# Vector order in the expert-pair pipeline, and the final combine of choice rows on the tensor engine

A Trainium2 kernel in raw Bass, reviewed for correctness before it was run.

## The reference

~~~python
import numpy as np
import jax
import jax.numpy as jnp
def _softmax(x, axis=-1):
    return jax.nn.softmax(x, axis=axis)
def _gelu(x):
    return jax.nn.gelu(x, approximate=True)
def _silu(x):
    return jax.nn.silu(x)
def _sigmoid(x):
    return jax.nn.sigmoid(x)
def _layernorm(x, axis=-1, eps=1e-05):
    m = jnp.mean(x, axis=axis, keepdims=True)
    v = jnp.var(x, axis=axis, keepdims=True)
    return (x - m) / jnp.sqrt(v + eps)
def _scatter_add(tgt, idx, src, axis=0):
    return tgt.at[idx].add(src)
def _segment_sum(src, seg, n):
    return jax.ops.segment_sum(src, seg, n)
kernel_name = 'mk_seq_postln_d1_jaxref_r8_47a452'
def setup_inputs(seed: int=0):
    np.random.seed(seed)
    _w = jnp.asarray
    def _L0_attn_setup():
        import jax, jax.numpy as jnp
        import numpy as np
        B, L, HID = (2, 512, 256)
        H, D = (16, HID // 16)
        C = 64
        LOWR = 16
        GLN = 16.0
        EPS = 1e-05
        def _gla_forward(x, Wq, Wk, Wv, Wg1, Wg2, bg2, Wgate, norm_w, Wo):
            Bx, Lx, _ = x.shape
            NC = Lx // C
            scale = D ** (-0.5)
            def heads(y):
                return y.reshape(Bx, Lx, H, D).transpose(0, 2, 1, 3)
            q = heads(x @ Wq)
            k = heads(x @ Wk)
            v = heads(x @ Wv)
            gk = heads(jax.nn.log_sigmoid(x @ Wg1 @ Wg2 + bg2) / GLN)
            def chunked(y):
                return y.reshape(Bx, H, NC, C, D).transpose(2, 0, 1, 3, 4)
            qc, kc, vc = (chunked(q), chunked(k), chunked(v))
            Gc = jnp.cumsum(chunked(gk), axis=3)
            tril = jnp.tril(jnp.ones((C, C), bool))
            S0 = jnp.zeros((Bx, H, D, D), jnp.float32)
            def step(S, inp):
                Q, K, V, G = inp
                Gbase = G[:, :, 0]
                qg = Q * scale * jnp.exp(G)
                o_inter = jnp.einsum('bhld,bhdv->bhlv', qg, S)
                Qh = Q * jnp.exp(G - Gbase[:, :, None]) * scale
                Kh = K * jnp.exp(Gbase[:, :, None] - G)
                A = jnp.einsum('bhld,bhsd->bhls', Qh, Kh)
                A = jnp.where(tril, A, 0.0)
                o_intra = jnp.einsum('bhls,bhsv->bhlv', A, V)
                glast = G[:, :, -1]
                Ks = K * jnp.exp(glast[:, :, None] - G)
                S_new = S * jnp.exp(glast)[..., None] + jnp.einsum('bhld,bhlv->bhdv', Ks, V)
                return (S_new, o_inter + o_intra)
            S_final, o_chunks = jax.lax.scan(step, S0, (qc, kc, vc, Gc))
            o = o_chunks.transpose(1, 3, 0, 2, 4).reshape(Bx, Lx, H, D)
            o = o_chunks.transpose(1, 2, 0, 3, 4).reshape(Bx, H, Lx, D).transpose(0, 2, 1, 3)
            o = o * jax.lax.rsqrt(jnp.mean(o * o, axis=-1, keepdims=True) + EPS) * norm_w
            o = o.reshape(Bx, Lx, HID)
            g = x @ Wgate
            o = o * (g * jax.nn.sigmoid(g))
            return (o @ Wo, S_final)
        def _reference_tuple_inner(x, Wq, Wk, Wv, Wg1, Wg2, bg2, Wgate, norm_w, Wo):
            return _gla_forward(x, Wq, Wk, Wv, Wg1, Wg2, bg2, Wgate, norm_w, Wo)
        key = jax.random.key(seed)
        ks = jax.random.split(key, 10)
        s = lambda fan_in: 1.0 / np.sqrt(fan_in)
        return {'x': jax.random.normal(ks[0], (B, L, HID), jnp.float32), 'Wq': jax.random.normal(ks[1], (HID, HID), jnp.float32) * s(HID), 'Wk': jax.random.normal(ks[2], (HID, HID), jnp.float32) * s(HID), 'Wv': jax.random.normal(ks[3], (HID, HID), jnp.float32) * s(HID), 'Wg1': jax.random.normal(ks[4], (HID, LOWR), jnp.float32) * s(HID), 'Wg2': jax.random.normal(ks[5], (LOWR, HID), jnp.float32) * s(LOWR), 'bg2': jax.random.normal(ks[6], (HID,), jnp.float32) * 0.1, 'Wgate': jax.random.normal(ks[7], (HID, HID), jnp.float32) * s(HID), 'norm_w': jnp.ones((D,), jnp.float32), 'Wo': jax.random.normal(ks[8], (HID, HID), jnp.float32) * s(HID)}
    _L0_attn_in = _L0_attn_setup()
    def _L0_ffn_setup():
        import jax, jax.numpy as jnp
        import numpy as np
        E = 64
        K = 6
        CAP = 64
        SCALE = 1.0
        H = 256
        I = 96
        SI = I * 2
        B, S = (2, 128)
        def _moe(x, gate_w, gate_up_proj, down_proj, shared_gate_w, shared_up_w, shared_down_w):
            b, s, h = x.shape
            T = b * s
            xf = x.reshape(T, h)
            scores = jax.nn.softmax(xf @ gate_w.T, axis=-1)
            topk_w, topk_idx = jax.lax.top_k(scores, K)
            topk_w = topk_w * SCALE
            flat_e = topk_idx.reshape(-1)
            order = jnp.argsort(flat_e)
            sorted_e = flat_e[order]
            sorted_tok = (order // K).astype(jnp.int32)
            sorted_w = topk_w.reshape(-1)[order]
            counts = jnp.zeros((E,), jnp.int32).at[flat_e].add(1)
            offsets = jnp.cumsum(counts) - counts
            pos = jnp.arange(T * K, dtype=jnp.int32) - offsets[sorted_e]
            buf_tok = jnp.full((E, CAP), T, jnp.int32).at[sorted_e, pos].set(sorted_tok, mode='drop')
            buf_w = jnp.zeros((E, CAP), x.dtype).at[sorted_e, pos].set(sorted_w, mode='drop')
            xp = jnp.concatenate([xf, jnp.zeros((1, h), x.dtype)], axis=0)
            gx = xp[buf_tok]
            gu = jnp.einsum('ech,ehi->eci', gx, gate_up_proj)
            g, u = jnp.split(gu, 2, axis=-1)
            hid = jax.nn.silu(g) * u
            eo = jnp.einsum('eci,eih->ech', hid, down_proj) * buf_w[..., None]
            routed = jnp.zeros((T + 1, h), x.dtype).at[buf_tok.reshape(-1)].add(eo.reshape(-1, h))[:T]
            shared = jax.nn.silu(xf @ shared_gate_w.T) * (xf @ shared_up_w.T) @ shared_down_w.T
            return (routed + shared).reshape(b, s, h)
        key = jax.random.key(seed)
        ks = jax.random.split(key, 7)
        x = jax.random.normal(ks[0], (B, S, H), jnp.float32)
        gate_w = jax.random.normal(ks[1], (E, H), jnp.float32) * 0.02
        gate_up_proj = jax.random.normal(ks[2], (E, H, 2 * I), jnp.float32) * 0.02
        down_proj = jax.random.normal(ks[3], (E, I, H), jnp.float32) * 0.02
        shared_gate_w = jax.random.normal(ks[4], (SI, H), jnp.float32) * 0.02
        shared_up_w = jax.random.normal(ks[5], (SI, H), jnp.float32) * 0.02
        shared_down_w = jax.random.normal(ks[6], (H, SI), jnp.float32) * 0.02
        return dict(x=x, gate_w=gate_w, gate_up_proj=gate_up_proj, down_proj=down_proj, shared_gate_w=shared_gate_w, shared_up_w=shared_up_w, shared_down_w=shared_down_w)
    _L0_ffn_in = _L0_ffn_setup()
    _d = {'L0_attn_x': _L0_attn_in['x'], 'L0_attn_Wq': _L0_attn_in['Wq'], 'L0_attn_Wk': _L0_attn_in['Wk'], 'L0_attn_Wv': _L0_attn_in['Wv'], 'L0_attn_Wg1': _L0_attn_in['Wg1'], 'L0_attn_Wg2': _L0_attn_in['Wg2'], 'L0_attn_bg2': _L0_attn_in['bg2'], 'L0_attn_Wgate': _L0_attn_in['Wgate'], 'L0_attn_norm_w': _L0_attn_in['norm_w'], 'L0_attn_Wo': _L0_attn_in['Wo'], 'L0_ffn_gate_w': _L0_ffn_in['gate_w'], 'L0_ffn_gate_up_proj': _L0_ffn_in['gate_up_proj'], 'L0_ffn_down_proj': _L0_ffn_in['down_proj'], 'L0_ffn_shared_gate_w': _L0_ffn_in['shared_gate_w'], 'L0_ffn_shared_up_w': _L0_ffn_in['shared_up_w'], 'L0_ffn_shared_down_w': _L0_ffn_in['shared_down_w']}
    _x0 = _d['L0_attn_x']
    _d['L0_attn_x'] = jax.random.normal(jax.random.fold_in(jax.random.key(seed), 1), (2, 512, 256), dtype=_x0.dtype)
    del _x0
    return _d
def reference(L0_attn_x, L0_attn_Wq, L0_attn_Wk, L0_attn_Wv, L0_attn_Wg1, L0_attn_Wg2, L0_attn_bg2, L0_attn_Wgate, L0_attn_norm_w, L0_attn_Wo, L0_ffn_gate_w, L0_ffn_gate_up_proj, L0_ffn_down_proj, L0_ffn_shared_gate_w, L0_ffn_shared_up_w, L0_ffn_shared_down_w):
    def _L0_attn_ref(x, Wq, Wk, Wv, Wg1, Wg2, bg2, Wgate, norm_w, Wo):
        import jax, jax.numpy as jnp
        import numpy as np
        B, L, HID = (2, 512, 256)
        H, D = (16, HID // 16)
        C = 64
        LOWR = 16
        GLN = 16.0
        EPS = 1e-05
        def _gla_forward(x, Wq, Wk, Wv, Wg1, Wg2, bg2, Wgate, norm_w, Wo):
            Bx, Lx, _ = x.shape
            NC = Lx // C
            scale = D ** (-0.5)
            def heads(y):
                return y.reshape(Bx, Lx, H, D).transpose(0, 2, 1, 3)
            q = heads(x @ Wq)
            k = heads(x @ Wk)
            v = heads(x @ Wv)
            gk = heads(jax.nn.log_sigmoid(x @ Wg1 @ Wg2 + bg2) / GLN)
            def chunked(y):
                return y.reshape(Bx, H, NC, C, D).transpose(2, 0, 1, 3, 4)
            qc, kc, vc = (chunked(q), chunked(k), chunked(v))
            Gc = jnp.cumsum(chunked(gk), axis=3)
            tril = jnp.tril(jnp.ones((C, C), bool))
            S0 = jnp.zeros((Bx, H, D, D), jnp.float32)
            def step(S, inp):
                Q, K, V, G = inp
                Gbase = G[:, :, 0]
                qg = Q * scale * jnp.exp(G)
                o_inter = jnp.einsum('bhld,bhdv->bhlv', qg, S)
                Qh = Q * jnp.exp(G - Gbase[:, :, None]) * scale
                Kh = K * jnp.exp(Gbase[:, :, None] - G)
                A = jnp.einsum('bhld,bhsd->bhls', Qh, Kh)
                A = jnp.where(tril, A, 0.0)
                o_intra = jnp.einsum('bhls,bhsv->bhlv', A, V)
                glast = G[:, :, -1]
                Ks = K * jnp.exp(glast[:, :, None] - G)
                S_new = S * jnp.exp(glast)[..., None] + jnp.einsum('bhld,bhlv->bhdv', Ks, V)
                return (S_new, o_inter + o_intra)
            S_final, o_chunks = jax.lax.scan(step, S0, (qc, kc, vc, Gc))
            o = o_chunks.transpose(1, 3, 0, 2, 4).reshape(Bx, Lx, H, D)
            o = o_chunks.transpose(1, 2, 0, 3, 4).reshape(Bx, H, Lx, D).transpose(0, 2, 1, 3)
            o = o * jax.lax.rsqrt(jnp.mean(o * o, axis=-1, keepdims=True) + EPS) * norm_w
            o = o.reshape(Bx, Lx, HID)
            g = x @ Wgate
            o = o * (g * jax.nn.sigmoid(g))
            return (o @ Wo, S_final)
        def _reference_tuple_inner(x, Wq, Wk, Wv, Wg1, Wg2, bg2, Wgate, norm_w, Wo):
            return _gla_forward(x, Wq, Wk, Wv, Wg1, Wg2, bg2, Wgate, norm_w, Wo)
        return _reference_tuple_inner(x, Wq, Wk, Wv, Wg1, Wg2, bg2, Wgate, norm_w, Wo)[0]
    def _L0_ffn_ref(x, gate_w, gate_up_proj, down_proj, shared_gate_w, shared_up_w, shared_down_w):
        import jax, jax.numpy as jnp
        import numpy as np
        E = 64
        K = 6
        CAP = 64
        SCALE = 1.0
        H = 256
        I = 96
        SI = I * 2
        B, S = (2, 128)
        def _moe(x, gate_w, gate_up_proj, down_proj, shared_gate_w, shared_up_w, shared_down_w):
            b, s, h = x.shape
            T = b * s
            xf = x.reshape(T, h)
            scores = jax.nn.softmax(xf @ gate_w.T, axis=-1)
            topk_w, topk_idx = jax.lax.top_k(scores, K)
            topk_w = topk_w * SCALE
            flat_e = topk_idx.reshape(-1)
            order = jnp.argsort(flat_e)
            sorted_e = flat_e[order]
            sorted_tok = (order // K).astype(jnp.int32)
            sorted_w = topk_w.reshape(-1)[order]
            counts = jnp.zeros((E,), jnp.int32).at[flat_e].add(1)
            offsets = jnp.cumsum(counts) - counts
            pos = jnp.arange(T * K, dtype=jnp.int32) - offsets[sorted_e]
            buf_tok = jnp.full((E, CAP), T, jnp.int32).at[sorted_e, pos].set(sorted_tok, mode='drop')
            buf_w = jnp.zeros((E, CAP), x.dtype).at[sorted_e, pos].set(sorted_w, mode='drop')
            xp = jnp.concatenate([xf, jnp.zeros((1, h), x.dtype)], axis=0)
            gx = xp[buf_tok]
            gu = jnp.einsum('ech,ehi->eci', gx, gate_up_proj)
            g, u = jnp.split(gu, 2, axis=-1)
            hid = jax.nn.silu(g) * u
            eo = jnp.einsum('eci,eih->ech', hid, down_proj) * buf_w[..., None]
            routed = jnp.zeros((T + 1, h), x.dtype).at[buf_tok.reshape(-1)].add(eo.reshape(-1, h))[:T]
            shared = jax.nn.silu(xf @ shared_gate_w.T) * (xf @ shared_up_w.T) @ shared_down_w.T
            return (routed + shared).reshape(b, s, h)
        return _moe(x, gate_w, gate_up_proj, down_proj, shared_gate_w, shared_up_w, shared_down_w)
    x = L0_attn_x
    x = _layernorm(x + _L0_attn_ref(x, L0_attn_Wq, L0_attn_Wk, L0_attn_Wv, L0_attn_Wg1, L0_attn_Wg2, L0_attn_bg2, L0_attn_Wgate, L0_attn_norm_w, L0_attn_Wo), axis=-1)
    x = _layernorm(x + _L0_ffn_ref(x, L0_ffn_gate_w, L0_ffn_gate_up_proj, L0_ffn_down_proj, L0_ffn_shared_gate_w, L0_ffn_shared_up_w, L0_ffn_shared_down_w), axis=-1)
    return x
_drawn_inputs = setup_inputs
def setup_inputs(seed=0):
    import zlib
    import numpy as np
    out = dict(_drawn_inputs(seed))
    spreads = {'L0_attn_norm_w': (1.0, 0.2)}
    factors = {'L0_ffn_gate_w': 8.0,
     'L0_ffn_gate_up_proj': 8.0,
     'L0_ffn_down_proj': 8.0,
     'L0_ffn_shared_gate_w': 3.925,
     'L0_ffn_shared_up_w': 3.885,
     'L0_ffn_shared_down_w': 3.876}
    for name, (base, spread) in spreads.items():
        noise = np.random.default_rng([zlib.crc32(name.encode()), seed]).standard_normal(out[name].shape)
        drawn = base * np.exp(spread * noise) if base else spread * noise
        out[name] = jnp.asarray(drawn.astype(out[name].dtype))
    for name, factor in factors.items():
        out[name] = (out[name] * factor).astype(out[name].dtype)
    return out
~~~

## The kernel before

This version passed the check below.

Parts that the change does not touch are left out, as marked.

~~~python
from contextlib import ExitStack
import numpy as np
import concourse.bass as bass
import concourse.mybir as mybir
F32 = mybir.dt.float32
U32 = mybir.dt.uint32
I32 = mybir.dt.int32
ALU = mybir.AluOpType
ACT = mybir.ActivationFunctionType
AX = mybir.AxisListType
P = 128
B, L, HID = 2, 512, 256
T = B * L
NT = T // P
TPB = L // P
KC = HID // P
H, D = 16, 16
C = 64
LOWR = 16
GLN = 16.0
EPS = 1e-5
E, K, CAP = 64, 6, 64
I = 96
SI = 192
SM = SI // I
NP = E // 2
ROW = HID + 3 * K
WCOL, ICOL, DCOL = HID, HID + K, HID + 2 * K
NOWHERE = 8192
RING = 12
GXR = 6
HEAD, TAIL = 4, 6
RING_FIRST, RING_END = HEAD - 2, NP - TAIL + 1
FIRST = RING_FIRST + RING
EXTRA = NP - RING_END
C_ID, C_BLK, C_TRI, C_ONE, C_CAUS, C_SCAN, C_EI, C_D, C_ECOL, C_PAR, C_EPS, C_END = np.cumsum(
# ... lines 37 to 59 left out
def build(nc, consts, x, Wq, Wk, Wv, Wg1, Wg2, bg2, Wgate, norm_w, Wo, gate_w, gup, down, sg_w, su_w, sd_w, out):
    slots = nc.dram_tensor("slot_rows", [E * CAP, ROW], F32, kind="Internal").ap()
    parts = nc.dram_tensor("choice_rows", [T * K, HID], F32, kind="Internal").ap()
    x_rows = x.rearrange("b (t p) h -> (b t) p h", p=P)
    out_rows = out.rearrange("b (t p) h -> (b t) p h", p=P)
    with ExitStack() as ctx:
        def sb(name, shape, dt=F32):
            return ctx.enter_context(nc.sbuf_tensor(name, shape, dt))
        def ps(name, shape):
            return ctx.enter_context(nc.psum_tensor(name, shape, F32))
        def sem(name):
            return ctx.enter_context(nc.semaphore(name))
# ... lines 72 to 81 left out
        cst = sb("cst", [P, C_END])
        ident, blk, tri, ones = (cst[:, a:a + P] for a in (C_ID, C_BLK, C_TRI, C_ONE))
        caus = cst[:, C_CAUS:C_CAUS + C].bitcast(I32)
        scan_keep = cst[:, C_SCAN:C_SCAN + KC * P]
# ... lines 86 to 116 left out
        EQ = sb("EQ", [P, KC * P])
        EK = sb("EK", [P, KC * P])
# ... lines 119 to 165 left out
        gxT = Sst[:, 0:2, :]
        sg = Sst[:, 2, 0:2 * I].rearrange("p (a n) -> p a n", a=2)
        hid = Sst[:, 3, 0:2 * I].rearrange("p (a n) -> p a n", a=2)
        hidT = Sst[0:I, 4, :].rearrange("p (a t) -> p a t", a=2)
        junk = sb("junk", [P, K])
        wsel = sb("wsel", [P, GXR])
# ... lines 172 to 175 left out
        sh_h = [sb(f"sh_h{b}", [I, SM, P]) for b in range(2)]
        base = x1_all
        cin = [wgu_r[:, 2 * m:2 * m + 2, :, :].rearrange("p a b n -> p (a b n)") for m in range(NT)]
        half_sum = [x1T_all[:, b * K // 2:(b + 1) * K // 2, :].rearrange("p a n -> p (a n)") for b in range(2)]
        bnf = sb("bnf", [P, 6])
        mvf = sb("mvf", [P, 2])
        vf_ln = sb("vf_ln", [P, 1])
        rstdf = sb("rstdf", [P, 1])
        res = [Sst[:, m, :] for m in range(NT)]
        tA, tB, QK, VO, PX, X7 = (ps(n, [P, 512]) for n in ("tA", "tB", "QK", "VO", "PX", "X7"))
        SC = ps("SC", [P, 4, 4 * C])
        SCb = SC[:, :, :].rearrange("p (b u) n -> p b (u n)", b=2)
        OG = VO
        XTb, GUb, DNb = (tA, tB), (QK, VO), (PX, X7)
        HTb = (SC[:, 0, :], SC[:, 2, :])
        SHb = (QK, tB)
        SDb = CSb = (SC[:, 0, :], SC[:, 2, :])
        s = {}
        for n in ("ident cst w_low w_val w_gate w_qk w_out raw nw xall fill zero pre prefilled wo_ready low1 "
                  "rawT rawE xTp xT lowp low Vp V zp qk absd expd lnd gk Dc ex ab kh qh kbd khTp Kt sc am fc Pp T0 T1 U "
                  "og sq sigm qbd ms msl rs sgt on of oTp oT Wop y mv vs vl rst x1 x1Tp x1T x1c x1Tc lgp lg mx ix nmx es idx oh "
                  "sel wr cum acc pm pos sf slot xrow rec "
                  "xtp xt gu sig hid hTp hT dn ev wd dsel dest "
                  "sgp sil shh sdp base hsum csp bnf mvf vfl rsf res").split():
            s[n] = sem("s_" + n)
        d_xin = [sem(f"d_xin{b}") for b in range(2)]
        d_scat = [sem(f"d_scat{b}") for b in range(2)]
        d_w = [sem(f"d_w{k}") for k in range(FIRST + EXTRA)]
        d_gx = [sem(f"d_gx{k}") for k in range(GXR)]
        d_put = [sem(f"d_put{k}") for k in range(GXR)]
        d_cin = [sem(f"d_cin{m}") for m in range(NT)]
        d_out = sem("d_out")
        EARLY = range(0, 5)
        LATE = range(5, NT)
        NRAW = 4 * 16
        def half(m, par, per):
            return (m + (1 if par else 2)) * (per // 2)
        def run_tiles(eng, body):
            for i in range(-2, 2):
                body(i, i % 2)
            with eng.Fori(1, NT // 2 - 1) as h:
                body(h * 2, 0)
                body(h * 2 + 1, 1)
            for i in range(NT - 2, NT + 2):
                body(i, i % 2)
        def run_pairs(eng, body):
            for k in range(HEAD):
                body(k, k, 0)
            with eng.Fori(0, (NP + 2 - HEAD - TAIL) // RING) as h:
                for k in range(HEAD, HEAD + RING):
                    body(h * RING + k, k, h)
            for p in range(NP + 2 - TAIL, NP + 2):
                body(p, p, 0)
        def run_shared(eng, body, tiles):
            for m in range(tiles.start, tiles.stop + 1):
                body(m, m < tiles.stop, m > tiles.start)
        def slot_loads(k, h):
            return h * (16 * RING // GXR) + (k // GXR + 1) * 16
        def put_done(k, h):
            return h * (16 * RING // GXR) + (k // GXR + 2) * 16
        def weight_loads(k, h):
            return h * 32 + ((k - RING_FIRST) // RING + 1) * 32 if RING_FIRST <= k < RING_END else 32
        block = ctx.enter_context(nc.Block())
        @block.sync
        def _(sp):
            def load_x(m, par):
                sp.dma_start(x_in[par][:, :], x_rows[m]).then_inc(d_xin[par], 16)
            def load_weight(t, w, n):
                sp.dma_start(t[:, :, :], w.rearrange("(c p) n -> p c n", p=P)).then_inc(s[n], 16)
            sp.dma_start(ident, consts[:, C_ID:C_ID + P]).then_inc(s["ident"], 16)
            load_x(0, 0)
            load_weight(wg1, Wg1, "w_low")
# ... lines 248 to 270 left out
            def load_weights(q):
                at = weight_place(q)
                sp.dma_start(wgu_r[:, at, :, :], gup[2 * q:2 * q + 2].rearrange("e (c p) n -> p (e c) n", p=P))\
                    .then_inc(d_w[at], 16)
                sp.dma_start(wdn_r[0:I, at, :, :], down[2 * q:2 * q + 2].rearrange("e p n -> p e n")).then_inc(d_w[at], 16)
            def load_slots(p):
                sp.dma_start(gx[:, p % GXR, :], slots[p * P:(p + 1) * P]).then_inc(d_gx[p % GXR], 16)
            for m in range(4, NT + 3):
                if m < NT:
                    sp.wait_ge(s["xTp"], m - 1)
                    load_x(m, m % 2)
                else:
                    sp.wait_ge(s["y"], m - 5)
                for q in range(2 * m - 8, 2 * m - 6):
                    load_weights(q)
            sp.wait_ge(s["og"], NT)
            for q in range(RING_END, NP):
                load_weights(q)
            for par in range(2):
                sp.wait_ge(d_scat[par], half(NT - 2 + par, par, K * 16))
            for p in range(GXR):
                load_slots(p)
            q = FIRST
            for p in range(GXR, NP):
                sp.wait_ge(s["xtp"], p - GXR + 1)
                sp.wait_ge(s["dsel"], p - GXR + 1)
                load_slots(p)
                if q < RING_END and p >= FIRST - 3 + (q - FIRST) * 3 // 2:
                    sp.wait_ge(s["dn"], q - RING + 1)
                    load_weights(q)
                    q += 1
            for k in range(GXR):
                sp.wait_ge(d_put[k], 16 * (1 + len(range(k, NP, GXR))))
            for m in range(NT):
                sp.dma_start(cin[m], parts[m * P * K:(m + 1) * P * K].rearrange("(p k) h -> p (k h)", k=K))\
                    .then_inc(d_cin[m], 16)
            for m in range(NT):
                sp.wait_ge(s["res"], m + 1)
                sp.dma_start(out_rows[m], res[m]).then_inc(d_out, 16)
            sp.wait_ge(d_out, 16 * NT)
        @block.gpsimd
        def _(pool):
            pool.memset(low[:, :], 1.0).then_inc(s["low1"], 1)
            pool.memset(filler[:, :, :], 0.0).then_inc(s["fill"], 1)
            pool.wait_ge(s["fill"], 1)
            pool.memset(filler[:, :, ICOL:ICOL + K], -1.0).then_inc(s["fill"], 1)
            pool.memset(zeros[:, :], 0.0).then_inc(s["zero"], 1)
            for b in range(2):
                pool.memset(Vbd[b][:, :, :], 0.0).then_inc(s["pre"], 1)
                pool.memset(Vz[b][:, :, :], 0.0).then_inc(s["pre"], 1)
            pool.memset(Qbd[:, :, :, :], 0.0).then_inc(s["pre"], 1)
            pool.memset(Am[:, :, :, :], 0.0).then_inc(s["pre"], 1)
            pool.memset(fb[1][:, :], 1.0).then_inc(s["pre"], 1)
            pool.memset(sel_acc[:, :], 0.0).then_inc(s["pre"], 1)
            for b in range(B):
                pool.memset(Sst[:, b * (TPB + 1), :], 0.0).then_inc(s["pre"], 1)
            def fill_choice_rows():
                pool.wait_ge(s["zero"], 1)
                pool.wait_ge(s["prefilled"], 16)
                for k in range(GXR):
                    a, b = k * T // P // GXR, (k + 1) * T // P // GXR
                    pool.dma_start(parts.rearrange("(p a) n -> p a n", p=P)[:, a * K:b * K, :].rearrange("p (a b) n -> p a (b n)", b=3),
                                   zeros[:, :].unsqueeze(1).to_broadcast([P, (b - a) * K // 3, 3 * HID])).then_inc(d_put[k], 16)
            def coefficients(m, par):
                pool.wait_ge(s["ab"], m + 1)
                if alive(m - 2, NT):
                    pool.wait_ge(s["T1"], m - 1)
                pool.nop(nofuse=True)
                for c in range(2):
                    a = fa[par][:, :].rearrange("p (g c) -> p c g", c=2)[:, c, :]
                    b = (fb[par] if c else fb[1 - par])[:, :].rearrange("p (g c) -> p c g", c=2)[:, 1 - c, :]
                    pool.tensor_tensor(fc[par][:, c, :], a, b, ALU.mult).then_inc(s["fc"], 1)
            def dispatch(m, par):
                pool.wait_ge(s["xrow"], m + 1)
                pool.wait_ge(s["wr"], m + 1)
                pool.wait_ge(s["slot"], m + 1)
                pool.nop(nofuse=True)
                for k in range(K):
                    pool.indirect_dma_start(slots, bass.IndirectOffsetOnAxis(ap=slot_u[par][:, k:k + 1], axis=0),
                                            rows[par][:, :], None, bounds_check=last_slot,
                                            oob_is_err=False).then_inc(d_scat[par], 16)
            def tile_step(i, par):
                if alive(i + 1, NT):
# ... lines 354 to 362 left out
            def put(p, k, h):
                if k >= 2:
                    q = (k - 2) % GXR
                    pool.wait_ge(s["dest"], p - 1)
                    pool.wait_ge(s["ev"], p - 1)
                    pool.nop(nofuse=True)
                    pool.indirect_dma_start(parts, bass.IndirectOffsetOnAxis(ap=dest[q][:, :], axis=0),
                                            eo[q][:, :], None, bounds_check=last_part, oob_is_err=False)\
                        .then_inc(d_put[q], 16)
            run_pairs(pool, put)
        @block.tensor
        def _(pe):
            def mm(o, a, b, start, stop=True):
                return pe.matmul(o, a, b, start=start, stop=stop, skip_group_check=True)
            def t_weights():
                pe.wait_ge(s["raw"], NRAW)
                for c in range(KC):
                    pe.transpose(SCb[:, 0, c * E:(c + 1) * E], raw_g[:, c * P:(c + 1) * P], ident[0:E, 0:E])
                for n, bank in enumerate((SCb[:, 1, :], PX)):
                    for c in range(KC):
                        for m in range(SM):
                            pe.transpose(bank[:, c * SI + m * I:c * SI + (m + 1) * I],
                                         raw_s[n][:, m, c * P:(c + 1) * P], ident[0:I, 0:I])
                for m in range(SM):
                    for c in range(KC):
                        last = pe.transpose(X7[0:I, m * HID + c * P:m * HID + (c + 1) * P],
                                            raw_d[:, c, m * I:(m + 1) * I], ident)
                last.then_inc(s["rawT"], 1)
            def t_x(m, par):
                if first(m):
                    pe.wait_ge(s["ident"], 16)
                pe.wait_ge(d_xin[par], half(m, par, 16))
                if alive(m - 3, NT):
                    pe.wait_ge(s["y"], m - 2)
                for c in range(KC):
                    last = pe.transpose(tA[:, c * P:(c + 1) * P], x_in[par][:, c * P:(c + 1) * P], ident)
                last.then_inc(s["xTp"], 1)
            def t_k(m, par):
                pe.wait_ge(s["kh"], m + 1)
                pe.wait_ge(s["qh"], m + 1)
                for c in range(KC):
                    last = pe.transpose(QK[:, c * P:(c + 1) * P], Kh[:, c, :], ident)
                last.then_inc(s["khTp"], 1)
            def scores(m, par):
# ... lines 407 to 412 left out
                for u in range(KC * 2):
                    last = mm(SC[:, u, :], Kbd[:, u, :, :].rearrange("p a s -> p (a s)"),
                              Qbd[:, u, :, :].rearrange("p j s -> p (j s)"), True)
                last.then_inc(s["sc"], 1)
            def t_o(m, par):
# ... lines 418 to 420 left out
                for c in range(KC):
                    last = pe.transpose(tA[:, 256 + c * P:256 + (c + 1) * P], of[:, c * P:(c + 1) * P], ident)
                last.then_inc(s["oTp"], 1)
            def low_rank(m, par):
# ... lines 425 to 430 left out
                for c in range(KC):
                    last = mm(QK[0:LOWR, HID:HID + P], wg1[:, c, :], xT[:, c, :], c == 0, c == KC - 1)
                last.then_inc(s["lowp"], 1)
            def values(m, par):
# ... lines 435 to 489 left out
            def count(m, par):
# ... lines 491 to 496 left out
                mm(PX[:, 0:E], tri, sel[:, :], True, False)
                mm(PX[:, 0:E], ones, sel_acc[:, :], False).then_inc(s["cum"], 1)
            def attend(m, par):
                if alive(m + 1, NT):
# ... lines 501 to 514 left out
            def logits(m, par):
# ... lines 516 to 518 left out
                for c in range(KC):
                    last = mm(X7[:, HID:HID + E], x1T[:, c, :], gwT[:, c, :], c == 0, c == KC - 1)
                last.then_inc(s["lgp"], 1)
            def shared_in(m, halves):
                par = m % 2
                if 0 in halves:
# ... lines 525 to 529 left out
                    elif m == LATE.start:
                        pe.wait_ge(s["hT"], NP)
                        pe.wait_ge(s["xt"], NP)
                    if m >= 2:
                        pe.wait_ge(s["shh"], m - 1)
                for a in halves:
                    for n in range(2):
                        for c in range(KC):
                            last = mm(SHb[par][0:I, (2 * a + n) * P:(2 * a + n + 1) * P], sT[n][:, c, a * I:(a + 1) * I],
                                      x1T_all[:, m, c * P:(c + 1) * P], c == 0, c == KC - 1)
                if SM - 1 in halves:
                    last.then_inc(s["sgp"], 1)
            def shared_step(m, gate_up, down_prev):
# ... lines 543 to 545 left out
                if down_prev:
# ... lines 547 to 549 left out
                    if m >= 3:
                        pe.wait_ge(s["base"], m - 2)
                    for a in range(SM):
                        last = mm(SDb[1 - par], sh_h[1 - par][:, a, :], sdT[:, a, :], a == 0, a == SM - 1)
                    last.then_inc(s["sdp"], 1)
            def tile_step(i, par):
# ... lines 556 to 600 left out
            for m in range(EARLY.start + 1, EARLY.stop + 1):
                shared_step(m, 1 < m < EARLY.stop, True)
            def pair_step(p, k, h):
                if alive(p, NP):
                    pe.wait_ge(d_gx[k % GXR], slot_loads(k, h))
                    if alive(p - 2, NP):
                        pe.wait_ge(s["xt"], p - 1)
                    elif p == 1:
                        pe.wait_ge(s["shh"], EARLY.stop)
                    for c in range(KC):
                        last = pe.transpose(XTb[k % 2][:, c * P:(c + 1) * P], gx[:, k % GXR, c * P:(c + 1) * P], ident)
                    last.then_inc(s["xtp"], 1)
                if alive(p - 2, NP):
                    if k == 2:
                        pe.wait_ge(s["base"], EARLY.stop)
                    pe.wait_ge(s["hid"], p - 1)
                    pe.transpose(HTb[k % 2][0:I, 0:P], hid[:, k % 2, :], ident).then_inc(s["hTp"], 1)
                if alive(p - 1, NP):
                    q, r = (k - 1) % 2, weight_place(k - 1)
                    pe.wait_ge(d_w[r], weight_loads(k - 1, h))
                    pe.wait_ge(s["xt"], p)
                    if alive(p - 3, NP):
                        pe.wait_ge(s["hid"], p - 2)
                    for c in range(KC):
                        for e in range(2):
                            last = mm(GUb[q][e * CAP:(e + 1) * CAP, 0:2 * I], gxT[:, q, c * P + e * CAP:c * P + (e + 1) * CAP],
                                      wgu_r[:, r, 2 * e + c, :], c == 0, c == KC - 1)
                    last.then_inc(s["gu"], 1)
                if alive(p - 2, NP):
                    q, r = k % 2, weight_place(k - 2)
                    pe.wait_ge(s["hT"], p - 1)
                    if alive(p - 4, NP):
                        pe.wait_ge(s["ev"], p - 3)
                    for e in range(2):
                        last = mm(DNb[q][e * CAP:(e + 1) * CAP, 0:HID], hidT[:, q, e * CAP:(e + 1) * CAP],
                                  wdn_r[0:I, r, e, :], True)
                    last.then_inc(s["dn"], 1)
            run_pairs(pe, pair_step)
            run_shared(pe, shared_step, LATE)
            for m in range(NT):
                pe.wait_ge(s["hsum"], m + 1)
                if m >= 2:
                    pe.wait_ge(s["res"], m - 1)
                else:
                    pe.wait_ge(s["base"], NT)
                for k in range(K // 2):
                    mm(CSb[m % 2], ident, half_sum[m % 2][:, k * HID:(k + 1) * HID], k == 0, False)
                mm(CSb[m % 2], ident, base[:, m, :], False).then_inc(s["csp"], 1)
        @block.scalar
        def _(act):
            act.preload_act_table_set("natural_log_exp_and_others")
            def copy(o, i):
                return act.activation(o, i, ACT.Copy)
            def gate_in(m, par):
                act.wait_ge(s["og"], m + 1)
                act.activation(sq[:, :], OG[:, 0:HID], ACT.Square).then_inc(s["sq"], 1)
            def rms(m, par):
                act.wait_ge(s["ms"], m + 1)
                act.activation(ms_ln[:, :], ms[:, :], ACT.Ln, bias=eps_col, scale=1.0 / D).then_inc(s["msl"], 1)
                act.wait_ge(s["msl"], m + 1)
                act.activation(rs[:, :], ms_ln[:, :], ACT.Exp, scale=-0.5).then_inc(s["rs"], 1)
            def ev_x(m, par):
                act.wait_ge(s["xTp"], m + 1)
                copy(xT[:, :, :].rearrange("p c t -> p (c t)"), tA[:, 0:256])
                copy(xTd[:, :, :, :], tA[:, 0:256].rearrange("p (u t) -> p u t", t=C).unsqueeze(2)
                     .to_broadcast([P, KC * 2, 2, C])).then_inc(s["xT"], 1)
            def ev_k(m, par):
                act.wait_ge(s["khTp"], m + 1)
                copy(Kt[:, :], QK[:, 0:HID]).then_inc(s["Kt"], 1)
            def ev_o(m, par):
                act.wait_ge(s["oTp"], m + 1)
                copy(oT[:, :, :].rearrange("p c t -> p (c t)"), tA[:, 256:512]).then_inc(s["oT"], 1)
            def ev_low(m, par):
                act.wait_ge(s["lowp"], m + 1)
                if first(m):
                    act.wait_ge(s["low1"], 1)
                copy(low[0:LOWR, :], QK[0:LOWR, HID:HID + P]).then_inc(s["low"], 1)
            def ev_v(m, par):
# ... lines 679 to 721 left out
            def keep_x1(m, par):
                act.wait_ge(s["x1"], m + 1)
                act.nop(nofuse=True)
                copy(x1_all[:, bass.ds(m, 1), :].rearrange("p a h -> p (a h)"), x1s[par][:, :]).then_inc(s["x1c"], 1)
            def keep_x1T(m, par):
                act.wait_ge(s["x1T"], m + 1)
                act.nop(nofuse=True)
                copy(x1T_all[:, bass.ds(m, 1), :].rearrange("p a h -> p (a h)"),
                     x1T[:, :, :].rearrange("p c t -> p (c t)")).then_inc(s["x1Tc"], 1)
            def fill_rows(m, par):
                act.wait_ge(s["x1c"], m + 1)
                if alive(m - 2, NT):
                    act.wait_ge(d_scat[par], half(m - 2, par, K * 16))
                act.nop(nofuse=True)
                copy(rows[par][:, 0:HID], x1_all[:, bass.ds(m, 1), :].rearrange("p a h -> p (a h)")).then_inc(s["xrow"], 1)
            def ev_logits(m, par):
# ... lines 738 to 811 left out
            def pair_step(p, k, h):
# ... lines 813 to 817 left out
                if alive(p - 1, NP):
                    q = (k - 1) % 2
                    act.wait_ge(s["gu"], p)
                    if alive(p - 3, NP):
                        act.wait_ge(s["hid"], p - 2)
                    act.activation(sg[:, q, :], GUb[q][:, 0:I], ACT.Silu).then_inc(s["sig"], 1)
                if alive(p - 2, NP):
                    q, r = k % 2, (k - 2) % GXR
                    act.wait_ge(s["dn"], p - 1)
                    act.wait_ge(s["wd"], p - 1)
                    act.wait_ge(d_put[r], put_done(k - 2 - GXR, h))
# ... lines 829 to 840 left out
        def _(dve):
# ... lines 842 to 849 left out
            def scale_wo():
                dve.wait_ge(s["w_out"], 16)
                dve.wait_ge(s["nw"], 16 * (P // D))
                for c in range(KC):
                    dve.tensor_scalar(wo[:, c, :], wo[:, c, :], nw_col[:, 0:1], None, ALU.mult).then_inc(s["wo_ready"], 1)
            def squares(m, par):
                dve.wait_ge(s["sq"], m + 1)
                dve.tensor_reduce(ms[:, :], sq[:, :].rearrange("p (h d) -> p h d", d=D), AX.X, ALU.add).then_inc(s["ms"], 1)
            def gated(m, par):
                dve.wait_ge(s["rs"], m + 1)
                dve.tensor_tensor(on[:, :].rearrange("p (h d) -> p h d", d=D),
                                  OG[:, 0:HID].rearrange("p (h d) -> p h d", d=D),
                                  rs[:, :].unsqueeze(2).to_broadcast([P, H, D]), ALU.mult).then_inc(s["on"], 1)
                dve.wait_ge(s["on"], m + 1)
                dve.tensor_tensor(of[:, :], on[:, :], sgate[par][:, :], ALU.mult).then_inc(s["of"], 1)
            def causal(m, par):
                dve.wait_ge(s["sc"], m + 1)
# ... lines 867 to 869 left out
            def post_sum(m, par):
# ... lines 871 to 873 left out
                dve.scalar_tensor_tensor(y[:, :], tA[:, 0:HID], 1.0, x_all[:, bass.ds(m, 1), :].rearrange("p a h -> p (a h)"),
                                         ALU.mult, ALU.add, accum_out=ysum[:, :]).then_inc(s["y"], 1)
            def post_mean(m, par):
                dve.wait_ge(s["y"], m + 1)
                dve.tensor_scalar(nmean[:, :], ysum[:, :], -1.0 / HID, None, ALU.mult).then_inc(s["mv"], 1)
            def post_norm(m, par):
                dve.wait_ge(s["rst"], m + 1)
# ... lines 881 to 908 left out
            def decay(m, par):
                dve.wait_ge(s["gk"], m + 1)
                dve.tensor_tensor_scan(Dc[:, :, :].rearrange("p u s -> p (u s)"), lsg[:, 0:HID], scan_keep, 0.0,
                                       ALU.add, ALU.mult).then_inc(s["Dc"], 1)
            def silu_gate(m, par):
                dve.wait_ge(s["sigm"], m + 1)
                dve.tensor_tensor(sgate[par][:, :], tB[:, HID:2 * HID], sigm[:, :], ALU.mult).then_inc(s["sgt"], 1)
            def decayed(m, par):
                dve.wait_ge(s["qk"], m + 1)
                dve.wait_ge(s["ex"], m + 1)
                dve.tensor_tensor(Kh[:, :, :].rearrange("p g t -> p (g t)"), QK[:, HID:2 * HID], EK[:, :], ALU.mult)\
                    .then_inc(s["kh"], 1)
                dve.scalar_tensor_tensor(Qh[par][:, :, :].rearrange("p g t -> p (g t)"), QK[:, 0:HID], D ** -0.5,
                                         EQ[:, :], ALU.mult, ALU.mult).then_inc(s["qh"], 1)
                dve.wait_ge(s["kh"], m + 1)
                for h in range(2):
                    last = dve.tensor_scalar(Kbd[:, :, h, :], Kh[:, :, :].rearrange("p g (c t) -> p (g c) t", c=2),
                                             cst[:, C_PAR + h:C_PAR + h + 1], None, ALU.mult)
                last.then_inc(s["kbd"], 1)
            def top8(m, par):
                dve.wait_ge(s["lg"], m + 1)
                dve.nop(nofuse=True)
                dve.max(mx8[:, :], lg[:, :]).then_inc(s["mx"], 1)
            def top8_index(m, par):
                dve.wait_ge(s["mx"], m + 1)
                dve.tensor_scalar(nmx[:, :], mx8[:, 0:1], -1.0, None, ALU.mult).then_inc(s["nmx"], 1)
                dve.max_index(ix8[:, :], mx8[:, :], lg[:, :]).then_inc(s["ix"], 1)
            def index_as_float(m, par):
# ... lines 937 to 945 left out
            def place(m, par):
# ... lines 947 to 949 left out
                dve.tensor_tensor(pm[:, :, :], PX[:, 0:E].unsqueeze(1).to_broadcast([P, K, E]), oh[:, :, :],
                                  ALU.mult).then_inc(s["pm"], 1)
                dve.tensor_tensor(sel_acc[:, :], sel_acc[:, :], sel[:, :], ALU.add).then_inc(s["acc"], 1)
                dve.wait_ge(s["rec"], m + 1)
                if alive(m - 2, NT):
                    dve.wait_ge(d_scat[par], half(m - 2, par, K * 16))
                dve.tensor_scalar(rows[par][:, WCOL:WCOL + K], e8[:, 0:K], erec[:, :], None, ALU.mult)
                dve.tensor_copy(rows[par][:, ICOL:ICOL + K], idx_f[:, :])
                dve.tensor_copy(rows[par][:, DCOL:DCOL + K], cst[:, bass.ds(C_D + m * K, K)]).then_inc(s["wr"], 1)
                dve.wait_ge(s["pm"], m + 1)
                dve.tensor_reduce(pos[:, :], pm[:, :, :], AX.X, ALU.add).then_inc(s["pos"], 1)
            def place_end(m, par):
                dve.wait_ge(s["pos"], m + 1)
                dve.tensor_scalar(over[:, :], pos[:, :], CAP - 0.5, float(NOWHERE), ALU.is_ge, ALU.mult)
                dve.scalar_tensor_tensor(slot_f[:, :], idx_f[:, :], float(CAP), pos[:, :], ALU.mult, ALU.add).then_inc(s["sf"], 1)
                dve.wait_ge(s["sf"], m + 1)
                dve.tensor_tensor(slot_u[par][:, :], slot_f[:, :], over[:, :], ALU.add).then_inc(s["slot"], 1)
            def shared_hidden(m):
# ... lines 968 to 971 left out
                u = SHb[par][0:I, :].rearrange("p (a n t) -> p a n t", a=SM, n=2)
                dve.tensor_tensor(sh_h[par][:, :, :], sh_g[par][:, :, :], u[:, :, 1, :], ALU.mult).then_inc(s["shh"], 1)
            def shared_step(m, gate_up, down_prev):
                if gate_up and m >= 2:
                    shared_hidden(m)
                if down_prev:
                    dve.wait_ge(s["sdp"], m)
                    dve.wait_ge(s["xrow"], m)
                    dve.tensor_tensor(base[:, m - 1, :], x1_all[:, m - 1, :], SDb[(m - 1) % 2], ALU.add).then_inc(s["base"], 1)
            def tile_step(i, par):
                now, nxt, prev = alive(i, NT), alive(i + 1, NT), alive(i - 1, NT)
# ... lines 983 to 1012 left out
                    shared_hidden(1)
                if prev and not last:
                    post_sum(i - 1, 1 - par)
                    post_mean(i - 1, 1 - par)
                if start:
                    keep_weights()
                if nxt:
                    silu_gate(i + 1, 1 - par)
                    decayed(i + 1, 1 - par)
                if last:
                    squares(i, par)
                if prev and not after:
                    post_norm(i - 1, 1 - par)
                if late:
                    place(i - 2, par)
                if now and not last:
                    squares(i, par)
                if after:
                    post_norm(i - 1, 1 - par)
                if late:
                    place_end(i - 2, par)
                if now:
                    gated(i, par)
                if nxt:
                    causal(i + 1, 1 - par)
                if start:
                    scale_wo()
            run_tiles(dve, tile_step)
            run_shared(dve, shared_step, EARLY)
            def pair_step(p, k, h):
                if alive(p, NP):
                    r = k % GXR
                    dve.wait_ge(d_gx[r], slot_loads(k, h))
                    dve.wait_ge(d_put[r], put_done(k - GXR, h))
                    ecol = cst[:, bass.ds(C_ECOL + p, 1)]
                    dve.scalar_tensor_tensor(junk[:, :], gx[:, r, ICOL:ICOL + K], ecol, gx[:, r, WCOL:WCOL + K],
                                             ALU.is_equal, ALU.mult, accum_out=wsel[:, r:r + 1]).then_inc(s["wd"], 1)
                    dve.wait_ge(s["wd"], p + 1)
                    dve.scalar_tensor_tensor(junk[:, :], gx[:, r, ICOL:ICOL + K], ecol, gx[:, r, DCOL:DCOL + K],
                                             ALU.is_equal, ALU.mult, accum_out=dsel[:, r:r + 1]).then_inc(s["dsel"], 1)
                    dve.wait_ge(s["dsel"], p + 1)
                    dve.tensor_scalar(dest[r][:, :], dsel[:, r:r + 1], float(NOWHERE), None, ALU.add).then_inc(s["dest"], 1)
                if alive(p - 2, NP):
                    dve.wait_ge(s["hTp"], p - 1)
                    if alive(p - 4, NP):
                        dve.wait_ge(s["dn"], p - 3)
                    dve.tensor_copy(hidT[:, k % 2, :], HTb[k % 2][0:I, 0:P]).then_inc(s["hT"], 1)
                if alive(p - 1, NP):
                    q = (k - 1) % 2
                    dve.wait_ge(s["sig"], p)
                    dve.tensor_tensor(hid[:, q, :], sg[:, q, :], GUb[q][:, I:2 * I], ALU.mult).then_inc(s["hid"], 1)
            run_pairs(dve, pair_step)
            run_shared(dve, shared_step, LATE)
            def halves(m):
                dve.wait_ge(d_cin[m], 16)
                if m >= 2:
                    dve.wait_ge(s["csp"], m - 1)
                dve.tensor_tensor(half_sum[m % 2][:, :], cin[m][:, 0:K // 2 * HID], cin[m][:, K // 2 * HID:K * HID], ALU.add)\
                    .then_inc(s["hsum"], 1)
            def stats(m):
                dve.wait_ge(s["csp"], m + 1)
                dve.bn_stats(bnf[:, :], CSb[m % 2]).then_inc(s["bnf"], 1)
                dve.wait_ge(s["bnf"], m + 1)
                dve.bn_aggr(mvf[:, :], bnf[:, :]).then_inc(s["mvf"], 1)
            def norm(m):
                dve.wait_ge(s["rsf"], m + 1)
                dve.tensor_scalar(res[m], CSb[m % 2], mvf[:, 0:1], rstdf[:, :], ALU.subtract, ALU.mult)\
                    .then_inc(s["res"], 1)
            halves(0)
            halves(1)
            for m in range(NT):
                stats(m)
                if m + 2 < NT:
                    halves(m + 2)
                norm(m)
_INS = ["L0_attn_x", "L0_attn_Wq", "L0_attn_Wk", "L0_attn_Wv", "L0_attn_Wg1", "L0_attn_Wg2", "L0_attn_bg2",
        "L0_attn_Wgate", "L0_attn_norm_w", "L0_attn_Wo", "L0_ffn_gate_w", "L0_ffn_gate_up_proj", "L0_ffn_down_proj",
        "L0_ffn_shared_gate_w", "L0_ffn_shared_up_w", "L0_ffn_shared_down_w"]
def kernel(**inputs):
    import concourse.bacc as bacc
    from concourse.bass_utils import run_bass_kernel_spmd
    nc = bacc.Bacc("TRN2", target_bir_lowering=False, num_devices=1)
    arrays = {"consts": constants()}
    args = [nc.dram_tensor("consts", arrays["consts"].shape, F32, kind="ExternalInput").ap()]
    for name in _INS:
        a = np.ascontiguousarray(inputs[name])
        arrays[f"in_{name}"] = a
        args.append(nc.dram_tensor(f"in_{name}", a.shape, mybir.dt.from_np(a.dtype), kind="ExternalInput").ap())
    args.append(nc.dram_tensor("result", (B, L, HID), F32, kind="ExternalOutput").ap())
    build(nc, *args)
    r = run_bass_kernel_spmd(nc, [arrays], core_ids=[0])
    return r.results[0]["result"]
~~~

## The change

The change shortens two critical paths. In the expert-pair loop the vector engine now serves the hidden-activation chain (`hidT`, `hid`) first and does the routing bookkeeping (`wsel`, `dsel`, `dest`) for the newest pair afterwards. In the final combine the residual base opens the PSUM accumulation. The last tile's six choice rows arrive as two half loads and are summed straight from `cin` by identity matmuls, which drops the vector half-sum for that tile.

~~~diff
--- before.py
+++ after.py
@@ -202,9 +202,9 @@
         d_scat = [sem(f"d_scat{b}") for b in range(2)]
         d_w = [sem(f"d_w{k}") for k in range(FIRST + EXTRA)]
         d_gx = [sem(f"d_gx{k}") for k in range(GXR)]
         d_put = [sem(f"d_put{k}") for k in range(GXR)]
-        d_cin = [sem(f"d_cin{m}") for m in range(NT)]
+        d_cin = [sem(f"d_cin{m}") for m in range(NT + 1)]
         d_out = sem("d_out")
         EARLY = range(0, 5)
         LATE = range(5, NT)
         NRAW = 4 * 16
@@ -300,11 +300,15 @@
                     load_weights(q)
                     q += 1
             for k in range(GXR):
                 sp.wait_ge(d_put[k], 16 * (1 + len(range(k, NP, GXR))))
-            for m in range(NT):
+            for m in range(NT - 1):
                 sp.dma_start(cin[m], parts[m * P * K:(m + 1) * P * K].rearrange("(p k) h -> p (k h)", k=K))\
                     .then_inc(d_cin[m], 16)
+            for a in range(2):
+                at = slice(a * (K // 2) * HID, (a + 1) * (K // 2) * HID)
+                sp.dma_start(cin[NT - 1][:, at], parts[(NT - 1) * P * K:].rearrange("(p k) h -> p (k h)", k=K)[:, at])\
+                    .then_inc(d_cin[NT - 1 + a], 16)
             for m in range(NT):
                 sp.wait_ge(s["res"], m + 1)
                 sp.dma_start(out_rows[m], res[m]).then_inc(d_out, 16)
             sp.wait_ge(d_out, 16 * NT)
@@ -637,16 +641,25 @@
                     last.then_inc(s["dn"], 1)
             run_pairs(pe, pair_step)
             run_shared(pe, shared_step, LATE)
             for m in range(NT):
-                pe.wait_ge(s["hsum"], m + 1)
+                if m < NT - 1:
+                    pe.wait_ge(s["hsum"], m + 1)
+                else:
+                    pe.wait_ge(d_cin[m], 16)
                 if m >= 2:
                     pe.wait_ge(s["res"], m - 1)
                 else:
                     pe.wait_ge(s["base"], NT)
+                mm(CSb[m % 2], ident, base[:, m, :], True, False)
+                rows_in = half_sum[m % 2] if m < NT - 1 else cin[m]
                 for k in range(K // 2):
-                    mm(CSb[m % 2], ident, half_sum[m % 2][:, k * HID:(k + 1) * HID], k == 0, False)
-                mm(CSb[m % 2], ident, base[:, m, :], False).then_inc(s["csp"], 1)
+                    last = mm(CSb[m % 2], ident, rows_in[:, k * HID:(k + 1) * HID], False)
+                if m == NT - 1:
+                    pe.wait_ge(d_cin[m + 1], 16)
+                    for k in range(K // 2, K):
+                        last = mm(CSb[m % 2], ident, rows_in[:, k * HID:(k + 1) * HID], False)
+                last.then_inc(s["csp"], 1)
         @block.scalar
         def _(act):
             act.preload_act_table_set("natural_log_exp_and_others")
             def copy(o, i):
@@ -1039,8 +1052,17 @@
                     scale_wo()
             run_tiles(dve, tile_step)
             run_shared(dve, shared_step, EARLY)
             def pair_step(p, k, h):
+                if alive(p - 2, NP):
+                    dve.wait_ge(s["hTp"], p - 1)
+                    if alive(p - 4, NP):
+                        dve.wait_ge(s["dn"], p - 3)
+                    dve.tensor_copy(hidT[:, k % 2, :], HTb[k % 2][0:I, 0:P]).then_inc(s["hT"], 1)
+                if alive(p - 1, NP):
+                    q = (k - 1) % 2
+                    dve.wait_ge(s["sig"], p)
+                    dve.tensor_tensor(hid[:, q, :], sg[:, q, :], GUb[q][:, I:2 * I], ALU.mult).then_inc(s["hid"], 1)
                 if alive(p, NP):
                     r = k % GXR
                     dve.wait_ge(d_gx[r], slot_loads(k, h))
                     dve.wait_ge(d_put[r], put_done(k - GXR, h))
@@ -1051,17 +1073,8 @@
                     dve.scalar_tensor_tensor(junk[:, :], gx[:, r, ICOL:ICOL + K], ecol, gx[:, r, DCOL:DCOL + K],
                                              ALU.is_equal, ALU.mult, accum_out=dsel[:, r:r + 1]).then_inc(s["dsel"], 1)
                     dve.wait_ge(s["dsel"], p + 1)
                     dve.tensor_scalar(dest[r][:, :], dsel[:, r:r + 1], float(NOWHERE), None, ALU.add).then_inc(s["dest"], 1)
-                if alive(p - 2, NP):
-                    dve.wait_ge(s["hTp"], p - 1)
-                    if alive(p - 4, NP):
-                        dve.wait_ge(s["dn"], p - 3)
-                    dve.tensor_copy(hidT[:, k % 2, :], HTb[k % 2][0:I, 0:P]).then_inc(s["hT"], 1)
-                if alive(p - 1, NP):
-                    q = (k - 1) % 2
-                    dve.wait_ge(s["sig"], p)
-                    dve.tensor_tensor(hid[:, q, :], sg[:, q, :], GUb[q][:, I:2 * I], ALU.mult).then_inc(s["hid"], 1)
             run_pairs(dve, pair_step)
             run_shared(dve, shared_step, LATE)
             def halves(m):
                 dve.wait_ge(d_cin[m], 16)
@@ -1081,9 +1094,9 @@
             halves(0)
             halves(1)
             for m in range(NT):
                 stats(m)
-                if m + 2 < NT:
+                if m + 2 < NT - 1:
                     halves(m + 2)
                 norm(m)
 _INS = ["L0_attn_x", "L0_attn_Wq", "L0_attn_Wk", "L0_attn_Wv", "L0_attn_Wg1", "L0_attn_Wg2", "L0_attn_bg2",
         "L0_attn_Wgate", "L0_attn_norm_w", "L0_attn_Wo", "L0_ffn_gate_w", "L0_ffn_gate_up_proj", "L0_ffn_down_proj",
~~~

## The check

The check is the build for the chip, then a run in the instruction-level simulator with its race detector on. The run must end, and the outputs must be finite and agree with the reference within bounds. The ways it can end:

A. it passes
B. a data race: two accesses to the same memory (SBUF, PSUM or DRAM) that nothing orders, a PSUM bank conflict among them
C. a semaphore race: a wait that different increments can meet, or an increment or clear that is not ordered with a wait and can change what the wait sees
D. deadlock or hang: instructions wait on each other for ever, whether the build finds the cycle, the simulator stops, or the run times out
E. NaN or inf turns up in an output or on the way
F. wrong values: finite, but they differ from the reference by more than the check allows
G. a read of memory that was never written or still holds another tile's data, or an access out of bounds
H. the build refuses the kernel: no space, an operand or instruction that the hardware rules do not allow, or a check of the builder such as low-precision accumulation
I. the chip stops the program with an error

## The review, before the run

**Reordered vector `pair_step`, deadlock.** Step p now needs `hTp >= p-1` and `sig >= p` before it produces `wd`, `dsel` and `dest` for pair p.
- The scalar engine at step p waits `wd >= p-1`, so it needs pair p-2, which the vector engine finished two steps earlier.
- Pool waits `dest >= p-1`, also pair p-2.
- `load_slots(p)` waits `dsel >= p-GXR+1`, which is pair p-6.
- None of these needs the bookkeeping of the current step.

**Weight ring.** This is the new indirect cycle to rule out, because `dsel(j)` now follows `hid(j-1)`, which needs weights j-1.
- Sync issues weight q after slot load p = 11 + (q-14)*3//2. That load needs `dsel` of pair p-6, hence weights p-7.
- For q=14, p=11, so it needs weight 4. For q=26, p=29, so it needs weight 22, itself issued at p=23.
- p-7 stays below q over the whole range 14..26.
- The `dn >= q-RING+1` waits concern pairs 2..14, whose slots are already loaded. No cycle exists.

**Reordered step, buffers.**
- `hidT` is guarded by `dn >= p-3`.
- `hid[q]` is rewritten after `hTp >= p-1`, which covers its previous reader, pair p-3. The copy of `hidT` still precedes the `hid` write, as before.
- `junk` is ordered by the `wd` and `dsel` waits inside the moved block.
- `wsel` and `dest` slots are guarded by `put_done(k - GXR, h)`, and `gx` by `dsel` and `xtp`. All of these waits on the vector engine moved with their instructions.
- In PSUM, `GUb` is read by scalar and then by vector through `sig`. `HTb` alternates banks, and the tensor engine's earlier `hT` wait covers its reuse.

**Final loads.** `d_cin` has nine entries.
- Tiles 0..6 use entries 0..6. The two halves of tile 7 use entries 7 and 8, so each has a single 16-count increment and one waiter.
- The slices are 0:768 and 768:1536 of 1536 columns, the same on both sides. They hold choices 0-2 and 3-5.
- `cin[7]` lies on `wgu_r` slots 14-15 (weights 27 and 28). The `d_put` waits still precede every `cin` load, so the last gate/up matmuls have finished with those slots.
- By count the kernel allocates about 155 semaphores, well under 256.

**Counts in the combine.**
- `halves` runs for 0, 1 and then m+2 < 7, so for tiles 0..6, and `hsum` reaches 7. The tensor engine's largest `hsum` wait is 7, at m=6.
- Tile 7 waits `d_cin[7]`, then `res >= 6`, then `d_cin[8]` before its second three matmuls.
- `csp` is attached to the final matmul of every tile and reaches 8, matching `stats(7)`.

**Combine buffers.**
- `half_sum[m % 2]` is rewritten only after `csp >= m-1`, and that increment now sits on the last matmul that reads it.
- `CSb` uses `SC[:, 0, :]` and `SC[:, 2, :]`, which are separate 2 KiB banks.
- Reuse waits `res >= m-1`. The first uses wait `base >= NT`, which also covers the base reads and the old `SDb` reads.
- Dropping `halves(7)` leaves `stats`/`norm` back to back at m=5, the pattern that m=6 already had.

**Accumulation.** The base matmul has start=True and clears the bank's written bits (the Trainium skill, "PSUM — Partial Sum Buffer"). Every later matmul has start=False and covers the same 256 columns, so all of them add. Several now carry stop=True before the group ends. That page says the last flag has no observable hardware effect, and `mm` passes `skip_group_check=True`.

**Shapes and numerics.** Operands are fp32, [128,128] identity by [128,256]. `parts` is prefilled with zeros, so `cin` holds no unwritten rows. Only the fp32 summation order changes.

The place that deserves least trust is the repeated stop=True inside one accumulation group. The moved vector block comes next.

A 90%, B 2%, C 1%, D 3%, E 0.5%, F 1.5%, G 0.5%, H 1.3%, I 0.2%

Forecast: A

## The result

The version passed the check.

## An earlier try

An earlier version of this change failed with a semaphore race:

~~~text
SemaphoreRace: PE (I-1664) waits for semaphore $252 d_cin7 >= 16, which can be met by SP (I-271) (incremented it to 16) and also by SP (I-272) (incremented it to 32): on hardware the wait may pass after either.
~~~

From that version to this one:

~~~diff
--- before.py
+++ after.py
@@ -197,19 +197,19 @@
                   "sel wr cum acc pm pos sf slot xrow rec "
                   "xtp xt gu sig hid hTp hT dn ev wd dsel dest "
                   "sgp sil shh sdp base hsum csp bnf mvf vfl rsf res").split():
             s[n] = sem("s_" + n)
         d_xin = [sem(f"d_xin{b}") for b in range(2)]
         d_scat = [sem(f"d_scat{b}") for b in range(2)]
         d_w = [sem(f"d_w{k}") for k in range(FIRST + EXTRA)]
         d_gx = [sem(f"d_gx{k}") for k in range(GXR)]
         d_put = [sem(f"d_put{k}") for k in range(GXR)]
-        d_cin = [sem(f"d_cin{m}") for m in range(NT)]
+        d_cin = [sem(f"d_cin{m}") for m in range(NT + 1)]
         d_out = sem("d_out")
         EARLY = range(0, 5)
         LATE = range(5, NT)
         NRAW = 4 * 16
         def half(m, par, per):
             return (m + (1 if par else 2)) * (per // 2)
         def run_tiles(eng, body):
             for i in range(-2, 2):
                 body(i, i % 2)
@@ -301,19 +301,19 @@
                     q += 1
             for k in range(GXR):
                 sp.wait_ge(d_put[k], 16 * (1 + len(range(k, NP, GXR))))
             for m in range(NT - 1):
                 sp.dma_start(cin[m], parts[m * P * K:(m + 1) * P * K].rearrange("(p k) h -> p (k h)", k=K))\
                     .then_inc(d_cin[m], 16)
             for a in range(2):
                 at = slice(a * (K // 2) * HID, (a + 1) * (K // 2) * HID)
                 sp.dma_start(cin[NT - 1][:, at], parts[(NT - 1) * P * K:].rearrange("(p k) h -> p (k h)", k=K)[:, at])\
-                    .then_inc(d_cin[NT - 1], 16)
+                    .then_inc(d_cin[NT - 1 + a], 16)
             for m in range(NT):
                 sp.wait_ge(s["res"], m + 1)
                 sp.dma_start(out_rows[m], res[m]).then_inc(d_out, 16)
             sp.wait_ge(d_out, 16 * NT)
         @block.gpsimd
         def _(pool):
             pool.memset(low[:, :], 1.0).then_inc(s["low1"], 1)
             pool.memset(filler[:, :, :], 0.0).then_inc(s["fill"], 1)
             pool.wait_ge(s["fill"], 1)
@@ -649,19 +649,19 @@
                 if m >= 2:
                     pe.wait_ge(s["res"], m - 1)
                 else:
                     pe.wait_ge(s["base"], NT)
                 mm(CSb[m % 2], ident, base[:, m, :], True, False)
                 rows_in = half_sum[m % 2] if m < NT - 1 else cin[m]
                 for k in range(K // 2):
                     last = mm(CSb[m % 2], ident, rows_in[:, k * HID:(k + 1) * HID], False)
                 if m == NT - 1:
-                    pe.wait_ge(d_cin[m], 32)
+                    pe.wait_ge(d_cin[m + 1], 16)
                     for k in range(K // 2, K):
                         last = mm(CSb[m % 2], ident, rows_in[:, k * HID:(k + 1) * HID], False)
                 last.then_inc(s["csp"], 1)
         @block.scalar
         def _(act):
             act.preload_act_table_set("natural_log_exp_and_others")
             def copy(o, i):
                 return act.activation(o, i, ACT.Copy)
             def gate_in(m, par):
~~~

## Which parts matter

Each of these was run through the same check:

- the change without its part at lines 641 to 641 (from `pe.wait_ge(s["hsum"], m + 1)`) of the kernel before: deadlocked ("DeadlockException: Deadlock detected! / simulate(): machine quiescent with 10 timeline(s) still parked — deadlock: /   core 0 I-1664: parked on SemWait { wait: SyncWait { sync_type: semaphore, id: 203, ant_name: Some("s_hsum"), wait_mode: sem_ge_imm, wait_value: Some(8), wait_reg: None }, receive_overhead_ns: 12 }")
- the change without its part at lines 1043 to 1043 (from `if alive(p, NP):`) of the kernel before: deadlocked ("DeadlockException: Deadlock detected! / simulate(): machine quiescent with 8 timeline(s) still parked — deadlock: /   core 0 I-1211: parked on DeviceAcquire { device: Engine { engine: PE, component: WAIT_STAGE }, role: OTHER, parts: DeviceParts { mask: 65535, mode: 0 } }")
- the change without its part at lines 1055 to 1085 (from `if alive(p - 2, NP):`) of the kernel before: failed with a data race ("RaceCondition: Single-core race (core 0) / WRITE(Sst) without proper synchronization with prior op READ(Sst) which is PE instruction #539, but this WRITE is only synchronized with PE instructions through #536. / Prior Instruction I-1211 :  PE Matmult wait:S[s_hid]>=1 out=[dt.float32@SC_set:[[1024, 96], [1, 128]]] in=[dt.float32@cst_set:[[979, 128], [1, 128]], dt.float32@Sst_set+768:[[2560, 128], [1, 96]]] start_tensor_calc=True stop_tensor_calc=True is_transpose=True tile_size=(128, 128) tile_position=(0, 0)  update:S[s_hTp]++1")

## Why

The earlier try and the three part-removal runs decide most of this.

**Two half loads of the last tile.** In the earlier try both loads incremented `d_cin[NT - 1]`, and the tensor engine waited for 16 and then for 32. The detector stopped it: the `d_cin7 >= 16` wait "can be met by SP (I-271)" and "also by SP (I-272)". A count of 16 on a shared semaphore does not say which half has landed. The Trainium skill, "DMA: Bandwidth & Descriptors", says why: up to 16 engines post their increments independently, so two transfers in flight can mix their counts. Now `.then_inc(d_cin[NT - 1 + a], 16)` uses entries 7 and 8, each with one increment and one wait. `pe.wait_ge(d_cin[m], 16)` covers choices 0 to 2, and `pe.wait_ge(d_cin[m + 1], 16)` precedes choices 3 to 5.

**Count of `hsum`.** The vector engine runs `halves(0)`, `halves(1)` and `halves(m + 2)` under `if m + 2 < NT - 1:`. That is tiles 0 to 6, so seven increments. The tensor engine therefore must not wait for eight. With the part at line 641 left out it did, and the simulator reported I-1664 parked on `s_hsum` with `wait_value: Some(8)`. In code order the vector engine then reaches `stats(7)`, which waits for `csp >= 8`. That increment stands after the parked tensor wait, so neither side moves.

The opposite slip, keeping `halves(7)`, would let the vector engine read all of `cin[7]` after only `d_cin[7]`, with nothing ordering the upper half. No run shows this by itself: the part at lines 1055 to 1085 also holds this guard, but the run without that part failed on `hid`.

**Moved vector block.** The block must be present exactly once.

- Left out at the new place and removed from the old one, nothing increments `hid`. The run deadlocked with tensor instruction I-1211 parked. That message names no semaphore, but the next run prints I-1211 as a transpose with `wait:S[s_hid]>=1`.
- Present at both places, trip p=1 writes `hid[:, 0, :]` twice. The first write lifts `hid` to 1 and releases the transpose of p=2. The second write's own wait is again `sig >= 1`, and the bookkeeping waits between the two writes order nothing against that transpose.

The race message for the second case fits this count. The read at `Sst_set+768` is `Sst[:, 3, ...]`, the q=0 part of `hid`. The write was ordered only through tensor instruction #536. Pair 0's last gate/up matmul is followed by two `gx` transposes and then the `hid` transpose, which makes #539.

In the passing version a step first waits `dve.wait_ge(s["hTp"], p - 1)`. The previous content of the same half of `hid` is pair p-3, whose transpose raised `hTp` to p-2, so the rewrite is ordered. The bookkeeping may come last because its users lag: the scalar engine waits `wd >= p - 1`, Pool waits `dest >= p - 1`, and the slot loads wait `dsel >= p - GXR + 1`.

**Accumulation.** `mm(CSb[m % 2], ident, base[:, m, :], True, False)` is the only start in the group, and all later matmuls pass `False` for start over the same 256 columns. Keeping the old `k == 0` start on the row matmuls would have dropped the base from the sum (not run). `csp` sits on the last matmul of each tile, so the vector engine's reads of `CSb` and its rewrites of `half_sum` stay ordered.

**Not settled.** No run isolates the base-first order, the repeated `stop=True` inside a group, or the new vector order against the old one with everything else kept. Of the runs shown, only the passing run carries them through to compared outputs. No timing is shown.

## On a chip

The simulator accepted `stop=True` on matmuls in the middle of an accumulation group. The PSUM page of the Trainium skill says the last flag had no observable effect on trn2 hardware, so the sum should hold there too, but no chip run is shown.

## The review in hindsight

The forecast was right. Two steps decided it: counting one increment and one waiter for each of `d_cin[7]` and `d_cin[8]`, which is exactly what the earlier try lacked, and counting `hsum` to seven against a largest wait of seven. The `hid` argument through `hTp >= p-1` covers the previous reader, pair p-3; the duplicated block instead raced with the transpose of the pair it had just written.

One step was weak. The review counted "about 155 semaphores, well under 256". The count is right, but the margin was assumed to be 256 minus the kernel's own semaphores. The tool messages give `s_hsum` id 203 and `d_cin7` id 252, a difference of 49 that matches the declaration order. By that numbering the first named semaphore is 100, and `d_out` is 254 in this version. If ids only run upward to 255, one is left. The messages do not show whether ids below 100 are free. The review had no ids to read, but it should have left the margin open.

Naming the repeated `stop=True` as least trusted was reasonable for the printed code, and it proved harmless in the run.

## What to carry to other kernels

When one load is split into two that are in flight together and have separate waits, give each part its own semaphore; a partial count on a shared one can be met by either part. When work for one trip is taken off an engine, recount that engine's increments and change every wait that expected the old total. When a block is moved, confirm that it runs exactly once per trip: dropping it stalled its consumer, and running it twice released the reader before the second write.
